# A change to a kernel

A Trainium2 kernel in Tile for eight cores. Each change is traced through the code before it is run; then its result is given, and at the end why.

## The inputs

From the reference program:

~~~python
kernel_name = 'mk_adj_seq_d1_adj_r2_a7f8b7'
~~~

The reference program's inputs, by name, type and shape, before any split over the cores:

~~~text
x: bfloat16 [8, 1024, 256]
adj: bfloat16 [8, 1024, 1024]
L0_gnn_Wq: bfloat16 [256, 256]
L0_gnn_bq: bfloat16 [256]
L0_gnn_Wk: bfloat16 [256, 256]
L0_gnn_bk: bfloat16 [256]
L0_gnn_Wv: bfloat16 [256, 256]
L0_gnn_bv: bfloat16 [256]
L0_gnn_Wo: bfloat16 [256, 256]
L0_gnn_bo: bfloat16 [256]
L0_gnn_gamma: bfloat16 [256]
L0_gnn_beta: bfloat16 [256]
~~~

## The kernel

This version passes the check below.

~~~python
import math
import concourse.bass as bass
from concourse import mybir
from concourse.libnrt import ArmIdentity, PhysicalAddress, get_dma_mask_from_physical
from concourse.masks import make_identity
BF = mybir.dt.bfloat16
F32 = mybir.dt.float32
AF = mybir.ActivationFunctionType
OP = mybir.AluOpType
N, D, H, DK = 1024, 256, 8, 32
NT = N // 128
CH = [(0, 2), (2, 2), (4, 2), (6, 1), (7, 1)]
SCALE = 1.0 / math.sqrt(DK)
SAFE, DOWN = 28.0, 2.0**-54
LOGICAL = [ArmIdentity(k, n=128).logical for k in range(128)]
def input_shard_spec():
    b = ("core_a", "core_b", "hbm")
    return {"x": (b, None, None), "adj": (b, None, None)}
def kernel(tc, ins, outs):
    nc = tc.nc
    x, adj, out = ins["x"][:, :, :], ins["adj"][:, :, :], outs[0][:, :, :]
    W = {k: ins["L0_gnn_W" + k][:, :] for k in "qkvo"}
    B = {k: ins["L0_gnn_b" + k][:] for k in "qkvo"}
    with (
        tc.tile_pool(name="const", bufs=1) as cp,
        tc.tile_pool(name="work", bufs=8) as wp,
        tc.tile_pool(name="small", bufs=4) as sp,
        tc.tile_pool(name="ps_s", bufs=3, space=bass.MemoryType.PSUM) as ps_s,
        tc.tile_pool(name="ps_o", bufs=1, space=bass.MemoryType.PSUM) as ps_o,
        tc.tile_pool(name="ps_m", bufs=1, space=bass.MemoryType.PSUM) as ps_m,
    ):
        ident = cp.tile([128, 128], BF, name="ident")
        make_identity(nc, ident[:])
        xr = x[0].rearrange("(p t) d -> p t d", t=NT)
        ar = adj[0].rearrange("(p t) k -> p t k", t=NT)
        xs = [cp.tile([128, 2, D], BF, name=f"xs{i}") for i in range(4)]
        wn = {k: cp.tile([128, 2, D], BF, name=f"wn_{k}") for k in "qkvo"}
        adjn = cp.tile([128, NT, N], BF, name="adjn")
        bqk = cp.tile([4, 128], BF, name="bqk")
        bv2 = cp.tile([2, 128], BF, name="bv2")
        bo = cp.tile([1, D], BF, name="bo")
        gb = cp.tile([128, 2, D], BF, name="gb")
        def load_x(eng, i):
            eng.dma_start(xs[i][:], xr[:, 2 * i : 2 * i + 2, :])
        def load_w(eng, k):
            eng.dma_start(wn[k][:], W[k].rearrange("(a p) d -> p a d", p=128))
        def load_adj(eng, c):
            t0, nt = CH[c]
            eng.dma_start(adjn[:, t0 : t0 + nt, :], ar[:, t0 : t0 + nt, :])
        load_x(nc.sync, 0)
        nc.scalar.dma_start(wn["k"][:, 0, :], W["k"][0:128, :])
        nc.sync.dma_start(wn["q"][:, 0, :], W["q"][0:128, :])
        nc.scalar.dma_start(bqk[0:2, :], B["q"].rearrange("(g p) -> g p", p=128))
        nc.scalar.dma_start(bqk[2:4, :], B["k"].rearrange("(g p) -> g p", p=128))
        load_x(nc.sync, 1)
        load_x(nc.sync, 2)
        load_x(nc.sync, 3)
        load_w(nc.sync, "v")
        load_adj(nc.sync, 0)
        nc.sync.dma_start(wn["k"][:, 1, :], W["k"][128:256, :])
        nc.sync.dma_start(wn["q"][:, 1, :], W["q"][128:256, :])
        load_adj(nc.sync, 1)
        load_w(nc.sync, "o")
        nc.sync.dma_start(bv2[:], B["v"].rearrange("(g p) -> g p", p=128))
        nc.sync.dma_start(bo[:], B["o"].unsqueeze(0))
        nc.sync.dma_start(gb[:, 0, :], ins["L0_gnn_gamma"][:].unsqueeze(0).to_broadcast([128, D]))
        nc.sync.dma_start(gb[:, 1, :], ins["L0_gnn_beta"][:].unsqueeze(0).to_broadcast([128, D]))
        for c in range(2, len(CH)):
            load_adj(nc.sync, c)
        one = cp.tile([128, 128], BF, name="one")
        nc.vector.memset(one[:], 1.0)
        mhalf = cp.tile([128, 2], F32, name="mhalf")
        nc.vector.memset(mhalf[:], -0.5)
        heads = cp.tile([128, 4], BF, name="heads")
        nc.vector.memset(heads[:], 0.0)
        for h in range(4):
            nc.vector.memset(heads[h * DK : (h + 1) * DK, h : h + 1], 1.0)
        heads_f = cp.tile([128, 4], F32, name="heads_f")
        nc.vector.tensor_copy(heads_f[:], heads[:])
        warm = sp.tile([128, 1], F32, name="warm")
        nc.scalar.activation(warm[:], mhalf[:, 0:1], AF.Exp)
        wT = {k: cp.tile([128, 2, D], BF, name=f"wT_{k}") for k in "qkvo"}
        xT = cp.tile([128, 2, N], BF, name="xT")
        qT = cp.tile([128, 2, N], BF, name="qT")
        kT = cp.tile([128, 2, N], BF, name="kT")
        v_sb = cp.tile([128, NT, H, DK + 1], BF, name="v_sb")
        nc.vector.memset(v_sb[:, :, :, DK : DK + 1], 1.0)
        adjT = [cp.tile([128, NT, nt, 128], BF, name=f"adjT{c}") for c, (_, nt) in enumerate(CH)]
        bT = cp.tile([128, 4], F32, name="bT")
        bvT = cp.tile([128, 2], BF, name="bvT")
        brow = cp.tile([1, D], BF, name="brow")
        onat = [cp.tile([128, 2, nt, 2, 128], BF, name=f"onat{c}") for c, (_, nt) in enumerate(CH)]
        oT = [cp.tile([128, 2, nt * 128], BF, name=f"oT{c}") for c, (_, nt) in enumerate(CH)]
        sq = cp.tile([128, 2, N], BF, name="sq")
        mx = cp.tile([128, 2], BF, name="mx")
        safe = cp.tile([1, 1], mybir.dt.int32, name="safe")
        ysb = [cp.tile([128, nt, D], BF, name=f"ysb{c}") for c, (_, nt) in enumerate(CH)]
        recv = [cp.tile([128, 8, nt * D], BF, name=f"recv{c}") for c, (_, nt) in enumerate(CH)]
        outv = out.rearrange("r (p t) d -> p r t d", t=NT)
        ET = mybir.EngineType
        ENGS = [ET.PE, ET.DVE, ET.Activation, ET.Pool, ET.SP]
        S_, V_ = nc.scalar, nc.vector
        LAST = len(CH) - 1
        fins = {}
        def ps(pool, shape, dt):
            if pool == "s":
                return ps_s.tile(shape, dt, name="s_ps", tag="s")
            if pool == "o":
                return ps_o.tile(shape, dt, name="o_ps", tag="o")
            return ps_m.tile(shape, dt, name="m_ps", tag="m")
        def evict(eng, dst, src, bias=None):
            if eng is nc.scalar:
                if bias is None:
                    nc.scalar.copy(dst, src)
                else:
                    nc.scalar.activation(dst, src, AF.Identity, bias=bias)
            elif bias is None:
                nc.vector.tensor_copy(dst, src)
            else:
                nc.vector.tensor_scalar(dst, src, bias, None, op0=OP.add)
        def w_mm(pt, k, gs):
            for a in range(2):
                for n, g in enumerate(gs):
                    nc.tensor.transpose(
                        pt[:, a, n * 128 : (n + 1) * 128], wn[k][:, g, a * 128 : (a + 1) * 128], ident[:]
                    )
        def x_mm(pt, i):
            for a in range(2):
                for j in range(2):
                    nc.tensor.transpose(
                        pt[:, a, j * 128 : (j + 1) * 128], xs[i][:, j, a * 128 : (a + 1) * 128], ident[:]
                    )
        def proj_mm(pp, k, g, i):
            for a in range(2):
                nc.tensor.matmul(
                    pp, wT[k][:, a, g * 128 : (g + 1) * 128], xT[:, a, i * 256 : (i + 1) * 256], start=(a == 0), stop=(a == 1)
                )
        def w_step(k, pool="m"):
            pt = ps(pool, [128, 2, 256], BF)
            w_mm(pt, k, [0, 1])
            return lambda: evict(V_, wT[k][:], pt[:])
        def wkq1_step():
            pt = ps("m", [128, 2, 2, 128], BF)
            w_mm(pt[:, 0], "k", [1])
            w_mm(pt[:, 1], "q", [1])
            def ev():
                evict(V_, wT["k"][:, :, 128:256], pt[:, 0])
                evict(V_, wT["q"][:, :, 128:256], pt[:, 1])
            return ev
        def p_step(k, g, pairs, pool="m", eng=V_):
            pp = ps(pool, [128, len(pairs) * 256], F32)
            for n, i in enumerate(pairs):
                proj_mm(pp[:, n * 256 : (n + 1) * 256], k, g, i)
            dst = (kT if k == "k" else qT)[:, g, pairs[0] * 256 : (pairs[-1] + 1) * 256]
            col = (2 if k == "k" else 0) + g
            return lambda: evict(eng, dst, pp[:], bias=bT[:, col : col + 1])
        def v_step(i, pool="m"):
            pp = ps(pool, [128, 2, D], F32)
            for j in range(2):
                for a in range(2):
                    nc.tensor.matmul(
                        pp[:, j, :], xT[:, a, (2 * i + j) * 128 : (2 * i + j + 1) * 128], wT["v"][:, a, :],
                        start=(a == 0), stop=(a == 1),
                    )
            return lambda: evict(
                V_, v_sb[:, 2 * i : 2 * i + 2, :, 0:DK], pp[:].rearrange("p t (h d) -> p t h d", h=H)
            )
        def brow_step():
            pt = ps("m", [128, 2], BF)
            nc.tensor.transpose(pt[:], bv2[:], ident[0:2, 0:2])
            nc.vector.tensor_copy(bvT[:], pt[:])
            pb = ps("m", [1, D], F32)
            for a in range(2):
                nc.tensor.matmul(pb[:], bvT[:, a : a + 1], wT["o"][:, a, :], start=(a == 0), stop=False)
            nc.tensor.matmul(pb[:], one[0:1, 0:1], bo[:], start=False, stop=True)
            return lambda: evict(V_, brow[:], pb[:])
        def adj_step(c, hf, pool="m"):
            nt = CH[c][1]
            nj = 8 // nt
            pt = ps(pool, [128, nj, nt, 128], BF)
            t0 = CH[c][0]
            src = adjn[:, t0 : t0 + nt, :].rearrange("p t (k j) -> p t j k", j=NT)
            for j in range(nj):
                for t in range(nt):
                    nc.tensor.transpose(pt[:, j, t, :], src[:, t, hf * nj + j, :], ident[:])
            return lambda: nc.vector.tensor_scalar(
                adjT[c][:, hf * nj : hf * nj + nj, :, :], pt[:], 1e-8, DOWN, op0=OP.max, op1=OP.mult
            )
        def o_step(c, gs, pool="m"):
            nt = CH[c][1]
            pt = ps(pool, [128, len(gs), nt, 128], BF)
            for n, g in enumerate(gs):
                for t in range(nt):
                    nc.tensor.transpose(pt[:, n, t, :], onat[c][:, bass.ds(ok[0], 1), t, g, :].squeeze(1), ident[:])
            return lambda: evict(
                V_, oT[c][:, gs[0] : gs[-1] + 1, :], pt[:].rearrange("p g t q -> p g (t q)")
            )
        ok = [None]
        def sq_step(k):
            src = qT if k == "q" else kT
            nc.vector.tensor_tensor(sq[:], src[:], src[:], op=OP.mult)
        def norm_step(k):
            pn = ps("m", [128, 2, NT, 4], F32)
            for g in range(2):
                for t in range(NT):
                    nc.tensor.matmul(
                        pn[:, g, t, :], sq[:, g, t * 128 : (t + 1) * 128], heads[:], start=True, stop=True
                    )
            j = "qk".index(k)
            return lambda: nc.vector.tensor_reduce(
                mx[:, j : j + 1], pn[:].rearrange("p g t h -> p (g t h)"), axis=mybir.AxisListType.X, op=OP.max
            )
        def flag_step():
            pf = ps("m", [1, 2, 128], F32)
            for j in range(2):
                nc.tensor.matmul(pf[:, j, :], mx[:, j : j + 1], ident[:], start=True, stop=True)
            def ev():
                m2 = sp.tile([1, 2], F32, name="m2")
                nc.vector.tensor_reduce(m2[:], pf[:], axis=mybir.AxisListType.X, op=OP.max)
                pr = sp.tile([1, 1], F32, name="pr")
                nc.vector.tensor_tensor(pr[:], m2[:, 0:1], m2[:, 1:2], op=OP.mult)
                nc.vector.tensor_scalar(safe[:], pr[:], (SAFE / SCALE) ** 2, None, op0=OP.is_le)
            return ev
        def guarded():
            ok[0] = nc.values_load(safe[0:1, 0:1], engines=ENGS, min_val=0, max_val=1,
                                   skip_runtime_bounds_check_because="is_le gives 0 or 1")
            with tc.If(ok[0] == 0):
                true_max()
        def true_max():
            la = cp.tile([128, N], F32, name="la")
            lg = cp.tile([128, N], F32, name="lg")
            qh = cp.tile([128, 128], BF, name="qh")
            pq = cp.tile([128, NT, 128], BF, name="pq")
            pqT = cp.tile([128, NT, 128], BF, name="pqT")
            st = cp.tile([128, 4], F32, name="sm")
            res = cp.tile([128, NT, D], BF, name="res")
            with tc.For_i(0, NT, 1) as t:
                nc.vector.tensor_scalar(
                    la[:].rearrange("p (j k) -> p j k", j=NT),
                    adjn[:, bass.ds(t, 1), :].squeeze(1).rearrange("p (k j) -> p j k", j=NT),
                    1e-8, None, op0=OP.max,
                )
                nc.scalar.activation(la[:], la[:], AF.Ln)
                with tc.For_i(0, 2, 1) as g, tc.For_i(0, 4, 1) as r:
                    nc.vector.tensor_scalar(
                        qh[:], qT[:, bass.ds(g, 1), bass.ds(t * 128, 128)].squeeze(1), heads_f[:, bass.ds(r, 1)], None,
                        op0=OP.mult,
                    )
                    for hf in range(2):
                        sc = ps("m", [128, 512], F32)
                        nc.tensor.matmul(
                            sc[:], qh[:], kT[:, bass.ds(g, 1), hf * 512 : (hf + 1) * 512].squeeze(1), start=True, stop=True
                        )
                        nc.vector.scalar_tensor_tensor(
                            lg[:, hf * 512 : (hf + 1) * 512], sc[:], SCALE, la[:, hf * 512 : (hf + 1) * 512],
                            op0=OP.mult, op1=OP.add,
                        )
                    nc.vector.tensor_reduce(st[:, 0:1], lg[:], axis=mybir.AxisListType.X, op=OP.max)
                    nc.vector.tensor_scalar(st[:, 1:2], st[:, 0:1], -1.0, None, op0=OP.mult)
                    nc.scalar.activation(
                        pq[:].rearrange("p j k -> p (j k)"), lg[:], AF.Exp, bias=st[:, 1:2], accum_out=st[:, 2:3]
                    )
                    nc.vector.reciprocal(st[:, 3:4], st[:, 2:3])
                    pt = ps("m", [128, NT, 128], BF)
                    for j in range(NT):
                        nc.tensor.transpose(pt[:, j, :], pq[:, j, :], ident[:])
                    nc.vector.tensor_copy(pqT[:], pt[:])
                    po = ps("m", [128, DK], F32)
                    for j in range(NT):
                        nc.tensor.matmul(
                            po[:], pqT[:, j, :], v_sb[:, j, bass.ds(g * 4 + r, 1), 0:DK].squeeze(1),
                            start=(j == 0), stop=(j == NT - 1),
                        )
                    nc.vector.tensor_scalar(
                        res[:, bass.ds(t, 1), bass.ds((g * 4 + r) * DK, DK)].squeeze(1), po[:], st[:, 3:4], None,
                        op0=OP.mult,
                    )
            for c, (t0, nt) in enumerate(CH):
                nc.vector.tensor_copy(
                    onat[c][:, 0].rearrange("p t g d -> p t (g d)"), res[:, t0 : t0 + nt, :]
                )
            nc.scalar.activation(st[:, 0:1], st[:, 1:2], AF.Exp)
        pys = {}
        def y_res(c, pool="m"):
            t0, nt = CH[c]
            py = pys[c] = ps(pool, [128, nt, D], F32)
            for t in range(nt):
                tt = t0 + t
                nc.tensor.matmul(py[:, t, :], ident[:], xs[tt // 2][:, tt % 2, :], start=(t == 0), stop=False,
                                 skip_group_check=True)
                nc.tensor.matmul(py[:, t, :], one[0:1, 0:128], brow[:], start=False, stop=False, skip_group_check=True)
        def y_proj(c, gs):
            nt = CH[c][1]
            for t in range(nt):
                for g in gs:
                    nc.tensor.matmul(
                        pys[c][:, t, :], oT[c][:, g, t * 128 : (t + 1) * 128], wT["o"][:, g, :],
                        start=False, stop=(g == 1), skip_group_check=True,
                    )
        lns, pows = {}, {}
        def ln_a(c):
            nt = CH[c][1]
            st = sp.tile([128, nt, 6], F32, name="st")
            lns[c] = st
            for t in range(nt):
                nc.vector.bn_stats(st[:, t, :], pys[c][:, t, :])
        def ln_b(c):
            nt = CH[c][1]
            py, st = pys[c], lns[c]
            mv = sp.tile([128, nt, 2], F32, name="mv")
            rs = sp.tile([128, nt], F32, name="rs")
            z = sp.tile([128, nt, D], F32, name="z")
            for t in range(nt):
                nc.vector.bn_aggr(mv[:, t, :], st[:, t, :])
            nc.vector.tensor_scalar(rs[:], mv[:, :, 1], 1e-5, None, op0=OP.add)
            pows[c] = lambda: nc.gpsimd.tensor_tensor(rs[:], rs[:], mhalf[:, 0:nt], op=OP.pow)
            for t in range(nt):
                nc.vector.scalar_tensor_tensor(
                    z[:, t, :], py[:, t, :], mv[:, t, 0:1], gb[:, 0, :], op0=OP.subtract, op1=OP.mult
                )
            def fin():
                for t in range(nt):
                    nc.vector.scalar_tensor_tensor(
                        ysb[c][:, t, :], z[:, t, :], rs[:, t : t + 1], gb[:, 1, :], op0=OP.mult, op1=OP.add
                    )
            fins[c] = fin
        with tc.collective(
            replica_groups=[list(range(8))], shared_outs=[r[:] for r in recv], sems=len(CH)
        ) as cc:
            def exchange(c):
                t0, nt = CH[c]
                for arm in tc.SwitchCoreId([mybir.EngineType.Pool, mybir.EngineType.SP], n=128):
                    me = arm.logical % 8
                    base = int(arm) // 8 * 8
                    zero = next(PhysicalAddress.from_phys(k) for k in range(base, base + 8) if LOGICAL[k] % 8 == 0)
                    if me:
                        cc.remote_dma(
                            recv[c][:, me, :],
                            ysb[c][:].rearrange("p t d -> p (t d)"),
                            remote_sem=cc.sems[c],
                            pid=zero.pnc,
                            routing_id=zero.rid,
                            dma_engine_mask=get_dma_mask_from_physical(arm.pa.phys, zero.phys),
                        )
                    else:
                        total = sum(
                            bin(get_dma_mask_from_physical(k, zero.phys)).count("1")
                            for k in range(base, base + 8)
                            if k != zero.phys
                        )
                        if c == 0:
                            cc.wait_entry_barrier(synchronizes=[recv[0][:]])
                        cc.wait_inc(cc.sems[c], total, acquire=[recv[c][:]])
                        nc.sync.dma_start(outv[:, 0, t0 : t0 + nt, :], ysb[c][:])
                        nc.sync.dma_start(
                            outv[:, 1:8, t0 : t0 + nt, :],
                            recv[c][:, 1:8, :].rearrange("p r (t d) -> p r t d", t=nt),
                        )
            bats = []
            for c, (t0, nt) in enumerate(CH):
                for g in range(2):
                    nb = 2 * nt
                    bats += [(c, g, i, nb) for i in range(nb)]
            n = len(bats)
            sps, pes, pms, ops = {}, {}, {}, {}
            fill = [None]
            def score(b):
                c, g, i, nb = bats[b]
                t0, nt = CH[c]
                nk = NT // nb
                s = [ps("s", [128, 2, nk, nt * 128], F32) for _ in range(2)]
                for k2 in range(nk):
                    kt = i * nk + k2
                    for h in range(4):
                        r = h * DK
                        nc.tensor.matmul(
                            s[h // 2][:, h % 2, k2, :],
                            kT[r : r + DK, g, kt * 128 : (kt + 1) * 128],
                            qT[r : r + DK, g, t0 * 128 : (t0 + nt) * 128],
                            start=True,
                            stop=True,
                        )
                sps[b] = s
            def soft(b):
                pes[b] = wp.tile([128, 4, 512], BF, name="pe")
                s = sps.pop(b)
                for lo, hi in [(0, 2), (2, 4)] if b < n - 1 else [(0, 2), (2, 3), (3, 4)]:
                    pr = lo // 2
                    nc.scalar.activation(
                        pes[b][:, lo:hi, :],
                        s[pr][:, lo - 2 * pr : hi - 2 * pr].rearrange("p h k q -> p h (k q)"),
                        AF.Exp,
                        scale=SCALE,
                    )
            def mask(b, eng, lo, hi):
                c, g, i, nb = bats[b]
                nt = CH[c][1]
                nk = NT // nb
                if b not in pms:
                    pms[b] = wp.tile([128, 4, nk, nt * 128], BF, name="pm")
                eng.tensor_tensor(
                    pms[b][:, lo:hi].rearrange("p h k q -> p h (k q)"),
                    pes[b][:, lo:hi, :],
                    adjT[c][:, i * nk : (i + 1) * nk, :, :]
                    .rearrange("p k t q -> p (k t q)")
                    .unsqueeze(1)
                    .to_broadcast([128, hi - lo, 512]),
                    op=OP.mult,
                )
            def pv(b):
                c, g, i, nb = bats[b]
                nt = CH[c][1]
                nk = NT // nb
                if i == 0:
                    full = ps("o", [128, 512], F32)
                    ops[c, g] = full[:, 0 : nt * 4 * (DK + 1)].rearrange("p (t h d) -> p t h d", t=nt, h=4)
                    fill[0] = full
                o, pm = ops[c, g], pms[b]
                for h in range(4):
                    for k2 in range(nk):
                        kt = i * nk + k2
                        for t in range(nt):
                            nc.tensor.matmul(
                                o[:, t, h, :],
                                pm[:, h, k2, t * 128 : (t + 1) * 128],
                                v_sb[:, kt, g * 4 + h, :],
                                start=(i == 0 and k2 == 0 and h == 0 and t == 0),
                                stop=(i == nb - 1 and k2 == nk - 1 and h == 3 and t == nt - 1),
                                skip_group_check=True,
                            )
                if 3 < b < n - 2:
                    for _ in range(0):
                        nc.tensor.matmul(
                            fill[0][:, 384:512], ident[:], ident[:], start=False, stop=False, skip_group_check=True
                        )
            def norm(b):
                c, g, i, nb = bats[b]
                nt = CH[c][1]
                if i == nb - 1:
                    o = ops[c, g]
                    rc = sp.tile([128, nt, 4, 1], F32, name="rc")
                    nc.vector.reciprocal(rc[:], o[:, :, :, DK : DK + 1])
                    nc.vector.tensor_tensor(
                        onat[c][:, 1, :, g, :].rearrange("p t (h d) -> p t h d", h=4),
                        o[:, :, :, 0:DK],
                        rc[:].to_broadcast([128, nt, 4, DK]),
                        op=OP.mult,
                    )
            with tc.manual_schedule(engines={ET.PE, ET.DVE, ET.Activation, ET.Pool}):
                wu = ps("m", [128, 512], F32)
                for _ in range(16):
                    nc.tensor.matmul(wu[:, 0:128], one[:], one[:], start=True, stop=True)
                wk0 = ps("s", [128, 2, 128], BF)
                w_mm(wk0, "k", [0])
                evict(V_, wT["k"][:, :, 0:128], wk0[:])
                x0 = ps("s", [128, 2, 256], BF)
                x_mm(x0, 0)
                evict(S_, xT[:, :, 0:256], x0[:])
                wq0 = ps("s", [128, 2, 128], BF)
                w_mm(wq0, "q", [0])
                evict(V_, wT["q"][:, :, 0:128], wq0[:])
                x1 = ps("o", [128, 2, 256], BF)
                x_mm(x1, 1)
                bp = ps("m", [128, 4], BF)
                nc.tensor.transpose(bp[:], bqk[:], ident[0:4, 0:4])
                nc.vector.tensor_copy(bT[:], bp[:])
                kp = ps("s", [128, 256], F32)
                proj_mm(kp[:], "k", 0, 0)
                qp = ps("s", [128, 256], F32)
                proj_mm(qp[:], "q", 0, 0)
                evict(V_, kT[:, 0, 0:256], kp[:], bias=bT[:, 2:3])
                evict(S_, qT[:, 0, 0:256], qp[:], bias=bT[:, 0:1])
                evict(V_, xT[:, :, 256:512], x1[:])
                x2 = ps("s", [128, 2, 2, 512], BF)
                x_mm(x2[:, 0, :, 0:256], 2)
                x_mm(x2[:, 0, :, 256:512], 3)
                evict(V_, xT[:, :, 512:1024], x2[:, 0, :, 0:512])
                score(0)
                p_step("k", 0, [1])()
                w_mm(x2[:, 1, :, 0:256], "v", [0, 1])
                evict(V_, wT["v"][:], x2[:, 1, :, 0:256])
                A, C, D1, D2, X = {}, {}, {}, {}, {}
                def put(d, w, f):
                    d.setdefault(w, []).append(f)
                def step2(w, f):
                    put(C, w, lambda: put(D1, w + 1, f()))
                put(A, 0, lambda: p_step("k", 0, [2, 3], "o"))
                put(C, 0, lambda: adj_step(0, 0))
                put(A, 1, wkq1_step)
                put(C, 1, lambda: adj_step(0, 1, "o"))
                put(A, 2, lambda: p_step("k", 1, [0, 1]))
                put(A, 2, lambda: p_step("q", 1, [0, 1], "o"))
                put(A, 3, lambda: v_step(0))
                put(A, 4, lambda: p_step("k", 1, [2, 3]))
                put(C, 4, lambda: v_step(1))
                put(A, 5, lambda: p_step("q", 0, [1]))
                put(C, 5, lambda: v_step(2))
                put(C, 6, lambda: v_step(3))
                put(A, 7, lambda: adj_step(1, 0))
                put(A, 8, lambda: adj_step(1, 1))
                put(C, 9, lambda: w_step("o"))
                put(C, 10, brow_step)
                put(C, 11, lambda: p_step("q", 0, [2, 3]))
                put(C, 12, lambda: p_step("q", 1, [2, 3]))
                step2(13, lambda: adj_step(2, 0))
                step2(14, lambda: adj_step(2, 1))
                put(D2, 10, lambda: sq_step("k"))
                step2(15, lambda: norm_step("k"))
                put(D2, 16, lambda: sq_step("q"))
                step2(16, lambda: norm_step("q"))
                step2(17, flag_step)
                GUARD = 18
                for c, w in ((0, 18), (1, 21), (2, 26)):
                    step2(w, lambda c=c: o_step(c, [0, 1]))
                    w += 1 if c != 1 else 2
                    put(C, w, lambda c=c: y_res(c))
                    put(C, w + 1, lambda c=c: y_proj(c, [0, 1]))
                    put(D1, w + 2, lambda c=c: ln_a(c))
                    put(D2, w + 2, lambda c=c: ln_b(c))
                    put(X, w + 2, lambda c=c: pows[c]())
                    put(D2, w + 3, lambda c=c: fins[c]())
                    put(X, w + 3, lambda c=c: exchange(c))
                step2(22, lambda: adj_step(3, 0))
                step2(25, lambda: adj_step(4, 0))
                step2(30, lambda: o_step(3, [0, 1]))
                PV, nxt = {}, 0
                for w in range(5, n):
                    k = 2 if w in (10, 17, 18) else 1
                    PV[w] = [b for b in range(nxt, nxt + k) if b <= w - 2]
                    nxt += len(PV[w])
                assert nxt == n - 2
                p, l = LAST - 1, LAST
                def dmask(b):
                    if b < n - 1:
                        mask(b, nc.vector, 2 if pool2(b) else 1, 4)
                    else:
                        mask(b, nc.vector, 1, 2)
                        mask(b, nc.vector, 2, 3)
                        mask(b, nc.vector, 3, 4)
                def pool2(b):
                    return b < 5 or b < n - 2 and (b % 2 == 0 or b > n - 6)
                for w in range(n):
                    soft(w)
                    if w + 1 < n:
                        score(w + 1)
                    evs = [fn() for fn in A.get(w, [])]
                    for fn in D1.get(w, []):
                        fn()
                    if evs:
                        evs.pop(0)()
                    if w:
                        dmask(w - 1)
                    for e in evs:
                        e()
                    pvs = PV.get(w, [])
                    for b in pvs[:1]:
                        pv(b)
                        norm(b)
                    for fn in D2.get(w, []):
                        fn()
                    if w == GUARD:
                        guarded()
                    for fn in C.get(w, []):
                        e = fn()
                        if e:
                            e()
                    for b in pvs[1:]:
                        pv(b)
                        norm(b)
                    mask(w, nc.gpsimd, 0, 2 if pool2(w) else 1)
                    for fn in X.get(w, []):
                        fn()
                y_res(p, "s")
                y_res(l)
                y_proj(p, [0, 1])
                pv(n - 2)
                dmask(n - 1)
                o_step(l, [0], "s")()
                ln_a(p)
                pv(n - 1)
                y_proj(l, [0])
                ln_b(p)
                pows[p]()
                norm(n - 1)
                o_step(l, [1], "s")()
                y_proj(l, [1])
                fins[p]()
                exchange(p)
                ln_a(l)
                ln_b(l)
                pows[l]()
                fins[l]()
                exchange(l)
~~~

## The check

Each version is built for the chip and then run in the instruction-level simulator with its race detector on. The run must end, and the outputs must be finite and agree with the reference within bounds. A version can fail by a data race, a semaphore race, a deadlock, NaN or inf, wrong values, a read of memory that it has not written, or a refusal by the build. The simulator fills memory that was never written with NaN and refuses most reads of bytes that still belong to an earlier tile. Tile gives a tile its slot at its first write; tiles of one tag take their slots in the order in which the code first writes them, while other ready work may be reordered; a deadlock over slots is found when the kernel is built.

## Change 1, to the kernel above

~~~diff
--- before.py
+++ after.py
@@ -23,7 +23,7 @@
     B = {k: ins["L0_gnn_b" + k][:] for k in "qkvo"}
     with (
         tc.tile_pool(name="const", bufs=1) as cp,
-        tc.tile_pool(name="work", bufs=8) as wp,
+        tc.tile_pool(name="work", bufs=7) as wp,
         tc.tile_pool(name="small", bufs=4) as sp,
         tc.tile_pool(name="ps_s", bufs=3, space=bass.MemoryType.PSUM) as ps_s,
         tc.tile_pool(name="ps_o", bufs=1, space=bass.MemoryType.PSUM) as ps_o,
@@ -165,10 +165,11 @@
             return lambda: evict(
                 V_, v_sb[:, 2 * i : 2 * i + 2, :, 0:DK], pp[:].rearrange("p t (h d) -> p t h d", h=H)
             )
-        def brow_step():
+        def bvT_step():
             pt = ps("m", [128, 2], BF)
             nc.tensor.transpose(pt[:], bv2[:], ident[0:2, 0:2])
-            nc.vector.tensor_copy(bvT[:], pt[:])
+            return lambda: nc.vector.tensor_copy(bvT[:], pt[:])
+        def brow_step():
             pb = ps("m", [1, D], F32)
             for a in range(2):
                 nc.tensor.matmul(pb[:], bvT[:, a : a + 1], wT["o"][:, a, :], start=(a == 0), stop=False)
@@ -196,9 +197,9 @@
                 V_, oT[c][:, gs[0] : gs[-1] + 1, :], pt[:].rearrange("p g t q -> p g (t q)")
             )
         ok = [None]
-        def sq_step(k):
+        def sq_step(k, g):
             src = qT if k == "q" else kT
-            nc.vector.tensor_tensor(sq[:], src[:], src[:], op=OP.mult)
+            nc.vector.tensor_tensor(sq[:, g, :], src[:, g, :], src[:, g, :], op=OP.mult)
         def norm_step(k):
             pn = ps("m", [128, 2, NT, 4], F32)
             for g in range(2):
@@ -397,7 +398,7 @@
                 nt = CH[c][1]
                 nk = NT // nb
                 if b not in pms:
-                    pms[b] = wp.tile([128, 4, nk, nt * 128], BF, name="pm")
+                    pms[b] = wp.tile([128, 4, nk, nt * 128], BF, name="pm", bufs=10)
                 eng.tensor_tensor(
                     pms[b][:, lo:hi].rearrange("p h k q -> p h (k q)"),
                     pes[b][:, lo:hi, :],
@@ -490,42 +491,44 @@
                 put(C, 1, lambda: adj_step(0, 1, "o"))
                 put(A, 2, lambda: p_step("k", 1, [0, 1]))
                 put(A, 2, lambda: p_step("q", 1, [0, 1], "o"))
-                put(A, 3, lambda: v_step(0))
-                put(A, 4, lambda: p_step("k", 1, [2, 3]))
-                put(C, 4, lambda: v_step(1))
-                put(A, 5, lambda: p_step("q", 0, [1]))
-                put(C, 5, lambda: v_step(2))
-                put(C, 6, lambda: v_step(3))
-                put(A, 7, lambda: adj_step(1, 0))
-                put(A, 8, lambda: adj_step(1, 1))
-                put(C, 9, lambda: w_step("o"))
-                put(C, 10, brow_step)
-                put(C, 11, lambda: p_step("q", 0, [2, 3]))
-                put(C, 12, lambda: p_step("q", 1, [2, 3]))
-                step2(13, lambda: adj_step(2, 0))
-                step2(14, lambda: adj_step(2, 1))
-                put(D2, 10, lambda: sq_step("k"))
-                step2(15, lambda: norm_step("k"))
-                put(D2, 16, lambda: sq_step("q"))
-                step2(16, lambda: norm_step("q"))
-                step2(17, flag_step)
-                GUARD = 18
-                for c, w in ((0, 18), (1, 21), (2, 26)):
+                step2(3, lambda: p_step("k", 1, [2, 3], "o"))
+                step2(3, lambda: v_step(0))
+                step2(4, lambda: v_step(1, "o"))
+                step2(5, lambda: p_step("q", 0, [1]))
+                step2(5, lambda: v_step(2, "o"))
+                step2(6, lambda: adj_step(1, 0))
+                step2(6, lambda: v_step(3, "o"))
+                step2(7, lambda: adj_step(1, 1))
+                step2(8, lambda: w_step("o"))
+                step2(9, bvT_step)
+                step2(10, brow_step)
+                put(D2, 11, lambda: sq_step("k", 0))
+                step2(12, lambda: p_step("q", 0, [2, 3]))
+                put(D2, 12, lambda: sq_step("k", 1))
+                step2(13, lambda: p_step("q", 1, [2, 3]))
+                step2(14, lambda: adj_step(2, 0))
+                step2(15, lambda: adj_step(2, 1))
+                step2(16, lambda: adj_step(3, 0))
+                step2(17, lambda: norm_step("k"))
+                put(D2, 18, lambda: sq_step("q", 0))
+                put(D2, 18, lambda: sq_step("q", 1))
+                step2(18, lambda: norm_step("q"))
+                step2(19, flag_step)
+                GUARD = 20
+                step2(25, lambda: adj_step(4, 0))
+                for c, w in ((0, 20), (1, 22), (2, 26)):
                     step2(w, lambda c=c: o_step(c, [0, 1]))
-                    w += 1 if c != 1 else 2
-                    put(C, w, lambda c=c: y_res(c))
+                    put(C, w + 1, lambda c=c: y_res(c))
                     put(C, w + 1, lambda c=c: y_proj(c, [0, 1]))
                     put(D1, w + 2, lambda c=c: ln_a(c))
                     put(D2, w + 2, lambda c=c: ln_b(c))
                     put(X, w + 2, lambda c=c: pows[c]())
                     put(D2, w + 3, lambda c=c: fins[c]())
                     put(X, w + 3, lambda c=c: exchange(c))
-                step2(22, lambda: adj_step(3, 0))
-                step2(25, lambda: adj_step(4, 0))
                 step2(30, lambda: o_step(3, [0, 1]))
                 PV, nxt = {}, 0
-                for w in range(5, n):
-                    k = 2 if w in (10, 17, 18) else 1
+                for w in range(8, n):
+                    k = 2 if w in (8, 9, 10, 11, 16, 20) else 1
                     PV[w] = [b for b in range(nxt, nxt + k) if b <= w - 2]
                     nxt += len(PV[w])
                 assert nxt == n - 2
~~~

### Trace

1. The diff, in order.
- Pool `work`: `bufs=8` to 7. This covers tag `pe`, and `pm` by default.
- `brow_step` is split. `bvT_step` now returns the `bvT` copy, and both parts use tag `m`.
- `sq_step` takes `g` and squares one half of `sq`.
- `pm` gets its own `bufs=10`.
- The window schedule is rewritten: more `step2` calls, tag `o` used for four early steps, `GUARD` 18 to 20, `adj_step(3, 0)` moved to 16.
- `y_res` moves into the window of `y_proj`.
- `PV` starts at 8, with doubles at 8, 9, 10, 11, 16 and 20.

2. Batch count and PV. Chunks 0 to 2 have nt=2, nb=4, so 8 batches each. Chunks 3 and 4 have nb=2, so 4 each, and n=32. Windows 8 to 31 are 24 trips, plus 6 doubles, which makes 30 = n-2, so the assert holds. By hand:
- w=8 takes 0,1; 9: 2,3; 10: 4,5; 11: 6,7; 12 to 15: 8 to 11.
- 16: 12,13; 17 to 19: 14 to 16; 20: 17,18; 21: 19; 31: 29.

The filter `b <= w - 2` is tight at w=20 (18) and drops nothing.

3. Do slots of `pe` or `pm` run into a cycle? `soft(w)` takes `pe(w)`. The last reader of `pe(w-7)` is `dmask(w-7)` in window w-6, so seven suffice. `pm(w)` is first written by `mask(w, nc.gpsimd, ...)` at the end of window w. At w=7, eight are live and none is freed. At w=8, `pv(0)` and `pv(1)` come first, and `pm(8)` takes the ninth slot. At w=10 the tile waits on `pv(0)`, placed in window 8. In the middle, w=19 waits on `pv(9)` of window 13. All precede on their queues, so there is no slot cycle.

4. Tag `m` and tag `o`, one slot each.
- Window 3: `o` goes to k1[2,3], `m` to v0. Both are evicted by D1 of window 4, before C4 writes v1 in `o`.
- Window 5: D1 evicts v1, then C5 writes q0[1] in `m` and v2 in `o`.
- Window 6 likewise, with v3 in `o`. D1 of window 7 evicts v3, and `pv(0)` takes `o` at window 8.
- `m` continues: adj(1,1) at 7, W_o at 8, bvT at 9, brow at 10, q0 at 12, q1 at 13, adj at 14 to 16, norms at 17 and 18, flag at 19.

Each D1 eviction precedes the next C write, so no two live tiles contend in the wrong order.

5. Readers of moved data.
- `wT["o"]` is evicted in D1 of 9 and `bvT` in D1 of 10. `brow_step` runs in C10, so both are written. `brow` is evicted in D1 of 11, and its first `y_res` is in window 21.
- `v_sb` is complete at D1 of 7, and `pv(0)` is at 8.
- kT g=1 pairs 2,3 are written at D1 of 4. `score(6)` reads them in window 5.
- qT g=0 pair 1 is written at D1 of 6. `score(8)` reads it in window 7.
- qT pairs 2,3 are written at D1 of 13 and 14. `score(16)` is in window 15, and g=1 of that chunk comes later.
- `adjT[1]` is finished at D1 of 8, before `mask(8)`. `adjT[2]` is finished at D1 of 16, before `mask(16)` at that window's end. `adjT[3]` is finished at 17 and `adjT[4]` at 26, before batches 24 and 28.

6. Norms and guard. `sq` for k is written in windows 11 and 12 and read by PE in C17. It is overwritten for q in D2 of 18 under a tracked WAR, and read in C18. `mx` columns are filled in D1 of 18 and 19, flag matmuls run in C19, and `safe` is written in D1 of 20. `guarded()` runs in window 20 after D1 and before C, so `ok[0]` exists for `o_step(0)` in C20. Tag `m` is free for `true_max` there.

7. Tail of the chunks.
- Chunk 0: o_step C20, `py` C21, ln in 22.
- Chunk 1: o_step C22 follows `ln_b(0)` in D2 of 22; `py` C23, ln in 24.
- adj(4,0) C25; chunk 2 o_step C26 after `norm(23)` in window 25; `py` C27, ln in 28.
- o_step(3) C30 after `norm(27)` in window 29.

The single `m` slot is handed over in order.

8. Space. PSUM: 3 slots of 4096 bytes (6 banks) plus one plus one gives 8. SBUF gained one 4096-byte tile (17 against 16), so the bytes are added, each tile rounded to 32.
- ident 256, xs 4096, wn 4096, adjn 16384, bqk/bv2/bo/gb 2048: 26880.
- one, mhalf, heads, heads_f 352: 27232. wT, xT, qT, kT 16384: 43616. v_sb 4224: 47840.
- adjT 16384: 64224. bT, bvT, brow 576: 64800. onat 8192, oT 4096, sq 4096: 81184. mx, safe 64: 81248.
- ysb 4096, recv 32768: 118112. `true_max` tiles 16672: 134784.
- work: pe 7 x 4096 = 28672, pm 10 x 4096 = 40960: 204416.
- small, four slots each: z 8192, the other seven tags 1024: 213632.

9. Which limit? On trn2 the Trainium skill's SBUF page leaves about 208 KiB per partition (224 less 16 of DMA scratch), which is 212992 bytes. The sum exceeds it by 640. The version before needed 209536 and fitted with 3456 to spare, less than the 4096 added. Without rounding the sum is 212908, 84 bytes inside, so the padding decides, and any scratch taken by `make_identity` or the collective only adds.

10. Weighing. The window schedule closes everywhere: producers precede readers, and slots of `pe`, `pm`, `m` and `o` are released in order. The only open place is the tenth `pm` buffer, with 640 bytes too many by the padded sum. That would be met at build, before any run. The margin is narrow and the limit is stated as approximate, so the forecast is a refusal for space with real doubt.

Verdict before the run: the build refuses it (chance of passing: 45 in 100).

### Result

The version was refused by the build.

~~~text
ValueError: Not enough space for pool "small" with 9 kb per partition, max_allocated=0 in MemoryType.SB. There was 8.21875 kb per partition left
Pool allocated at kernel.py:34
~~~

## Trying a fix

Steps 8 and 9 found it: `small` needs 9 kb, 9216 bytes; 8.21875 kb, 8416 bytes, remained, so 800 are missing, against the predicted 640. The tenth `pm` buffer overfilled SBUF. One `pe` buffer returns 4096 bytes, and only `pe` still takes the `work` default.

~~~diff
--- before.py
+++ after.py
@@ -24,5 +24,5 @@
     with (
         tc.tile_pool(name="const", bufs=1) as cp,
-        tc.tile_pool(name="work", bufs=7) as wp,
+        tc.tile_pool(name="work", bufs=6) as wp,
         tc.tile_pool(name="small", bufs=4) as sp,
         tc.tile_pool(name="ps_s", bufs=3, space=bass.MemoryType.PSUM) as ps_s,
~~~

The work pool falls from 17 to 16 tiles of 4096 bytes, the count that fitted before the change; 3296 bytes should remain. The new risk is `pe` reuse: `soft(w)` now waits for the readers of `pe(w-6)`, the last being `dmask(w-6)` in window w-5, five windows earlier, so no cycle arises. All ten `pm` buffers stay. What remains is a fault in the rewritten window schedule that the refusal hid; the recounted producers and evictions all precede their readers. Chance of passing: 91 in 100.

The patched version passed the check.

The pass confirms the shortage and the forecast: one 4096-byte tile less makes the pools fit, and the rewritten window schedule passes too, though not run on a chip. The patch cures the fault. It gives up the seventh `pe` slot, so `soft(w)` waits on batch w-6, and keeps all ten `pm` slots. `pm` with nine slots would free as much; `pm(w)` would then wait on `pv(w-9)`, placed in an earlier window.

## Why change 1 failed

The deciding rule is that all slots of all SBUF pools open at the same time must fit one partition together, so the pool refused need not be the one that grew. The build states the exact remainder; the Trainium skill's SBUF page gives about 208 KiB. Before the change, 16 tiles of `pe` and `pm` left 3296 bytes beyond the need of `small`, and that margin protected it.

On a chip. The build refuses this version, so no program exists and nothing reaches a chip.

The trace in hindsight. The forecast was right. Steps 8 and 9 decided it: `pe` plus `pm` at 17 tiles, and 204416 bytes before `small`, recount correctly.

Step 9 misstates the margin. "The sum exceeds it by 640" is right against 212992 but is not the shortage, which is 800: the usable total is 212832 by the trace's sum, 160 below 212992. "with 3456 to spare" should be 3296. "84 bytes inside" also counts against 212992, and "so the padding decides" is false: 212908 is 76 above 212832. Step 10 repeats "640 bytes too many".

The result settles the doubt over the approximate limit. The origin of the 160 bytes is not printed. The schedule checks in steps 2 to 7 could not be tested on this version, but the patched version keeps that window schedule and passes. Step 3 counts for seven `pe` slots; the patched version has six.

To carry over. When a change trades slots between tags of one pool, add up slots times padded tile bytes over every SBUF pool open at the same time; a net gain of one 4096-byte tile can make an untouched pool, here `small`, the one refused. Near the limit, treat the skill's roughly 208 KiB as an upper figure, since 160 bytes less were available here.
